# A change to a kernel

A Trainium2 kernel in raw Bass. Each change is traced through the code before it is run; then its result is given, and at the end why.

## The inputs

From the reference program:

~~~python
kernel_name = 'mk_adj_resnorm_d2_adj_r2_4d058d'
~~~

The reference program's inputs, by name, type and shape:

~~~text
x: float32 [3327, 256]
adj: float32 [3327, 3327]
L0_gnn_Wks: float32 [8, 256, 64]
L0_gnn_Wqs: float32 [8, 256, 64]
L0_gnn_Wvs: float32 [8, 256, 64]
L0_gnn_Wo: float32 [8, 64, 256]
L1_gnn_W_sa: float32 [256, 256]
L1_gnn_a_sa: float32 [1, 512]
L1_gnn_W_gcnb: float32 [256, 256]
L1_gnn_b_gcnb: float32 [256]
L1_gnn_Wa: float32 [1, 512]
L1_gnn_ba: float32 [1]
L1_gnn_Wb: float32 [1, 512]
L1_gnn_bb: float32 [1]
~~~

## The kernel

This version passes the check below. Parts that the changes do not touch are left out, as marked.

~~~python
from contextlib import ExitStack
from itertools import zip_longest
import concourse.bass as bass
from concourse import mybir
F32 = mybir.dt.float32
BF16 = mybir.dt.bfloat16
U32 = mybir.dt.uint32
I32 = mybir.dt.int32
ALU = mybir.AluOpType
ACT = mybir.ActivationFunctionType
AX_X = mybir.AxisListType.X
P = 128
# ... lines 13 to 17 left out
ET = 5
# ... lines 19 to 27 left out
    def has(self, k):
        return not isinstance(self.u, int) or 0 <= self.t + k < self.count
# ... lines 30 to 44 left out
        self.eng, self.sem, self.per, self.base, self.n = eng, sem, per, tile.t * per, 0
# ... lines 46 to 57 left out
def sparse_path(nc, dram, scratch, flag, out):
# ... lines 59 to 61 left out
    HK = dram["Wq"].shape[1]
    H = HK // KD
    DC = D // P
    HC = HK // P
# ... lines 66 to 70 left out
    XW = D + 4
    kv_table, x_table = scratch
    assert SW * SEGS == NP and NT % 2 == 0 and NT >= 6
    with ExitStack() as ctx:
        def sb(name, shape, dt=F32):
            return ctx.enter_context(nc.sbuf_tensor(name, shape, dt))
        def sem(name):
            return ctx.enter_context(nc.semaphore(name))
# ... lines 79 to 91 left out
        Q = sb("f_Q", [P, NT, HK])
# ... lines 93 to 103 left out
        ring = sb("f_ring", [P, 2 * ET * 2 * HK])
# ... lines 105 to 110 left out
        with ExitStack() as ph:
# ... lines 112 to 115 left out
            adjb = [ring[:, b * SEGS * SB:(b + 1) * SEGS * SB].rearrange("p (s w) -> p s w", s=SEGS) for b in range(2)]
            w0 = 2 * SEGS * SB
            wqkv = ring[:, w0:w0 + 3 * DC * HK].rearrange("p (w c m) -> p w c m", w=3, c=DC)
            ones8 = sb1("f_ones8", [P, 8])
            xt = [sb1(f"f_xt{b}", [P, DC, P]) for b in range(2)]
            kvrow = [sb1(f"f_kvrow{b}", [P, 2 * HK]) for b in range(2)]
# ... lines 122 to 154 left out
            with nc.Block() as block:
# ... lines 156 to 201 left out
                def _(pe):
                    pe.wait_ge(s_load, 48)
                    pe.wait_ge(s_const, 13)
                    def proj(tl, w):
                        for dc in range(DC):
                            mm = nc.tensor.matmul(Bqkv[w][:, 0:HK], xt[tl.b][:, dc, :], wqkv[:, w, dc, :],
# ... lines 208 to 231 left out
                def _(act):
                    def body(tl):
# ... lines 234 to 240 left out
                        if tl.has(0):
                            wait(act, s_kvout[b], u * 16)
                            act.wait_ge(s_proj, t * 3 + 2)
                            nc.scalar.activation(kvrow[b][:, 0:HK], Bqkv[1][:, 0:HK], ACT.Copy).then_inc(s_pcopy, 1)
                            nc.scalar.activation(flat(Q[:, bass.ds(t, 1), :]), Bqkv[0][:, 0:HK], ACT.Copy,
                                                 scale=KD ** -0.5).then_inc(s_pcopy, 1)
                            act.wait_ge(s_proj, t * 3 + 3)
                            nc.scalar.activation(kvrow[b][:, HK:2 * HK], Bqkv[2][:, 0:HK], ACT.Copy).then_inc(s_pcopy, 1)
                            act.wait_ge(s_pcopy, t * 3 + 3)
                            passed(act)
                            act.dma_start(kv_table[bass.ds(t * P, P), :], kvrow[b][:]).then_inc(s_kvout[b], 16)
                    sweep(act, NT, 2, body)
                @block.vector
                def _(dve):
                    nc.vector.memset(ones8[:], 1.0).then_inc(s_ones, 1)
                    for b in range(2):
                        nc.vector.memset(adjb[b][:, :, SW:SB], 1.0).then_inc(s_ones, 1)
                    dve.wait_ge(s_ones, 3)
                    dve.wait_ge(s_const, 13)
                    def rows(tl):
                        u, b, t = tl.u, tl.b, tl.t
                        wait(dve, s_g, t - 1)
                        wait(dve, s_end, t * 3)
                        dve.wait_ge(s_adj[b], u * 16 + 16)
                        nc.vector.memset(beat[:], 0.0).then_inc(s_beat, 1)
                        for s in range(SEGS):
                            f = nc.vector.max_index(found[:, s * 8:(s + 1) * 8], ones8[:], adjb[b][:, s, :])
                        f.then_inc(s_find, 1)
                    def rows_steps(tl):
                        b, t = tl.b, tl.t
                        step = Chain(dve, s_row, tl, ROWSTEPS)
                        dve.wait_ge(s_find, t + 1)
                        dve.wait_ge(s_beat, t + 1)
                        step(nc.vector.tensor_scalar(valid[:], found[:], float(SW), None, ALU.is_lt), then=False)
                        step(nc.vector.tensor_tensor(G_in[b][:, 0:NS], found[:], seg0[:], ALU.add), then=False)
                        yield
                        dve.wait_ge(s_row, t * ROWSTEPS + 1)
                        step(nc.vector.tensor_tensor_scan(count[:], ones[:, 0:NS], valid[:], 0.0, ALU.mult, ALU.add), then=False)
                        step(nc.vector.tensor_scalar(row(full_all, t, SEGS), valid[:, 7:NS:8], 1.0, None, ALU.mult), then=False)
                        yield
# ... lines 281 to 288 stand in the diff
                        nc.vector.tensor_copy(G_in[b][:, GC - 2:GC - 1], BO[:, 0:1]).then_inc(s_end, 1)
                        nc.vector.tensor_tensor(row(end_all, t), BO[:, 0:1], count[:, NS - 1:NS], ALU.add).then_inc(s_end, 1)
                    def edges_steps(tl):
                        b, t = tl.b, tl.t
                        step = Chain(dve, s_edge, tl, EDGESTEPS)
                        dve.wait_ge(s_gcopy, t + 1)
                        r1 = row(rank1_all, t, ET)
                        step(nc.vector.tensor_tensor(r1, edge1[:], G[:, :, GC - 2], ALU.subtract), then=False)
                        step(nc.vector.tensor_scalar(row(row1_all, t, ET), G[:, :, GC - 1], 1.0, None, ALU.mult), then=False)
                        yield
                        dve.wait_ge(s_edge, t * EDGESTEPS + 1)
                        step(nc.vector.tensor_tensor(pick[:], G[:, :, NS:2 * NS], r1.unsqueeze(2).to_broadcast([P, ET, NS]),
                                                     ALU.is_equal), then=False)
                        yield
                        dve.wait_ge(s_edge, t * EDGESTEPS + 3)
                        step(nc.vector.tensor_tensor(pick[:], pick[:], G[:, :, 0:NS], ALU.mult))
                        step(nc.vector.tensor_reduce(node[:], pick[:], AX_X, ALU.add), then=False)
                        yield
                        dve.wait_ge(s_edge, t * EDGESTEPS + 5)
                        step(nc.vector.scalar_tensor_tensor(out=same[:], in0=row(row1_all, t, ET), scalar=row(tile0, t), in1=node[:],
                                                            op0=ALU.add, op1=ALU.is_equal), then=False)
                        step(nc.vector.tensor_scalar(row(idx_all, t, ET), node[:], OFF, None, ALU.add), then=False)
                        yield
                        dve.wait_ge(s_edge, t * EDGESTEPS + 6)
                        step(nc.vector.tensor_scalar(row(skip_all, t, ET), same[:], NONE, None, ALU.mult), then=False)
                    def body(tl):
                        if tl.has(0):
# ... lines 316 to 323 stand in the diff
        with ExitStack() as ph:
            def pb(name, shape):
                return ph.enter_context(nc.psum_tensor(name, shape, F32))
            def sb2(name, shape, dt=F32):
                return ph.enter_context(nc.sbuf_tensor(name, shape, dt))
            kv = [[ring[:, (b * ET + c) * 2 * HK:(b * ET + c + 1) * 2 * HK] for c in range(ET)] for b in range(2)]
            wo = sb2("f_wo", [P, HC, D])
            own = [sb2(f"f_own{b}", [P, 2 * HK]) for b in range(2)]
            prod = [sb2(f"f_prod{b}", [P, HK]) for b in range(2)]
            score = [sb2(f"f_score{b}", [P, ET, H]) for b in range(2)]
            oscore = [sb2(f"f_oscore{b}", [P, H]) for b in range(2)]
            hot = sb2("f_hot", [P, ET, RANKS])
            spread = sb2("f_spread", [P, ET, H, RANKS])
            absent = sb2("f_absent", [P, RANKS])
            byrank = sb2("f_byrank", [P, H, RANKS])
            top = sb2("f_top", [P, H])
            top1 = sb2("f_top1", [P, H])
            top2 = sb2("f_top2", [P, H])
            expo = sb2("f_expo", [P, (ET + 1) * H])
            prob = [sb2(f"f_prob{b}", [P, (ET + 1) * H]) for b in range(2)]
            pv = [sb2(f"f_pv{c}", [P, HK]) for c in range(ET)]
            opv = [sb2(f"f_opv{b}", [P, HK]) for b in range(2)]
            den = sb2("f_den", [P, H])
            top3 = sb2("f_top3", [P, H, 3], BF16)
            rest = sb2("f_rest2", [P, H])
            ranksum = [sb2(f"f_ranksum{b}", [P, H]) for b in range(2)]
            att = sb2("f_att", [P, HK])
            attn = iota_e[:, 0:HK]
            attT = att
            Bq = [pb(f"f_Bq{b}", [P, 512]) for b in range(2)]
            BM, BE, BO, BT, BR, BS = (pb(n, [P, 512]) for n in ("f_BM", "f_BE", "f_BOut", "f_BT", "f_BR", "f_BS"))
            ident_b = sb2("f_ident_b", [P, P], BF16)
            s_clear = sem("f_clear")
            s_wo = sem("f_wo")
            s_xs = sem("f_xs")
            s_stage = sem("f_stage")
            s_kv = [[sem(f"f_kv{b}{c}") for c in range(ET)] for b in range(2)]
            s_own = [sem(f"f_own{b}") for b in range(2)]
            s_qe = sem("f_qe")
            s_mul = sem("f_mul")
            s_dot = sem("f_dot")
            s_ident_b = sem("f_ident_b")
            s_turned = sem("f_turned")
            s_selT = sem("f_selT")
            s_oprod = sem("f_oprod")
            s_oscore = sem("f_oscore")
            s_hot = sem("f_hot")
            s_byrank = sem("f_byrank")
            s_top = sem("f_top")
            s_rowp = sem("f_rowp")
            s_ranksum = sem("f_ranksum")
            TOP = 10
            s_tope = sem("f_tope")
            s_absent = sem("f_absent")
            s_expo = sem("f_expo")
            s_prob = sem("f_prob")
            s_pvp = sem("f_pvp")
            s_pva = sem("f_pva")
            s_opv = sem("f_opv")
            s_out = sem("f_outp")
            s_att = sem("f_att")
            s_attn = sem("f_attn")
            s_stats = sem("f_stats")
            s_attT = sem("f_attT")
# ... lines 388 to 393 stand in the diff
                @block.sync
                def _(sp):
                    sp.dma_start(wo[:], dram["Wo"].rearrange("(c p) d -> p c d", p=P)).then_inc(s_wo, 16)
                    sp.dma_start(xs[:], x.rearrange("(t p) d -> p t d", p=P)).then_inc(s_xs, 16)
                    def body(tl):
                        wait(sp, s_opv, tl.t - 1)
                        sp.dma_start(own[tl.b][:], kv_table[bass.ds(tl.t * P, P), :]).then_inc(s_own[tl.b], 16)
# ... lines 401 to 407 stand in the diff
                        if c < ON_POOL:
                            wait(pool, s_pvp, (tl.t - 2) * ON_POOL + c + 1)
                        else:
                            wait(pool, s_pva, (tl.t - 2) * (ET - ON_POOL) + c - ON_POOL + 1)
                        passed(pool)
                        pool.indirect_dma_start(
                            out=kv[tl.b][c], out_offset=None, in_=kv_table,
                            in_offset=bass.IndirectOffsetOnAxis(ap=idx[tl.b][:, c:c + 1], axis=0),
                            bounds_check=NP - 1, oob_is_err=False).then_inc(s_kv[tl.b][c], 16)
                    def product(tl, c):
                        b, t = tl.b, tl.t
                        if c == 0:
                            pool.wait_ge(s_prob, t + 1)
                        wait(pool, s_out, (t - 1) * ET + ORDER.index(c) + 1)
                        pool.tensor_tensor(pv[c][:].rearrange("p (h k) -> p h k", h=H),
                                           kv[b][c][:, HK:2 * HK].rearrange("p (h k) -> p h k", h=H),
                                           prob[b][:, c * H:(c + 1) * H].unsqueeze(2).to_broadcast([P, H, KD]),
                                           ALU.mult).then_inc(s_pvp, 1)
                    def own_values(tl):
                        b, t = tl.b, tl.t
                        wait(pool, s_att, (t - 1) * 3)
                        pool.tensor_tensor(opv[b][:].rearrange("p (h k) -> p h k", h=H),
                                           own[b][:, HK:2 * HK].rearrange("p (h k) -> p h k", h=H),
                                           prob[b][:, ET * H:(ET + 1) * H].unsqueeze(2).to_broadcast([P, H, KD]),
                                           ALU.mult).then_inc(s_opv, 1)
                    def own_keys(tl):
                        pool.wait_ge(s_own[tl.b], tl.u * 16 + 16)
                        wait(pool, s_oscore, tl.t * 2)
                        passed(pool)
                        pool.tensor_tensor(own[tl.b][:, 0:HK], flat(Q[:, bass.ds(tl.t, 1), :]), own[tl.b][:, 0:HK], ALU.mult).then_inc(s_oprod, 1)
# ... lines 438 to 443 stand in the diff
                        for c in range(ET):
                            if tl.has(-1) and c < ON_POOL:
                                product(tl.at(-1), c)
                            if tl.has(-1) and c == ON_POOL:
                                own_values(tl.at(-1))
                            if tl.has(1):
                                gather(tl.at(1), c)
                    sweep(pool, NT, 1, body)
                @block.scalar
                def _(act):
                    def stage(tl):
                        nc.scalar.activation(idx[tl.b][:], row(idx_all, tl.t, ET), ACT.Copy)
                        nc.scalar.activation(sel[tl.b][:], row(sel_all, tl.t, EW), ACT.Copy).then_inc(s_stage, 1)
                    def values(q, c):
                        wait(act, s_out, (q.t - 1) * ET + ORDER.index(c) + 1)
                        for h in range(H):
                            a = nc.scalar.activation(pv[c][:, h * KD:(h + 1) * KD],
                                                     kv[q.b][c][:, HK + h * KD:HK + (h + 1) * KD], ACT.Copy,
                                                     scale=prob[q.b][:, c * H + h:c * H + h + 1])
                        a.then_inc(s_pva, 1)
                    nc.scalar.activation(ident_b[:], ident[:], ACT.Copy).then_inc(s_ident_b, 1)
                    stage(Tile(0, 0, NT))
                    def body(tl):
                        if tl.has(-1):
                            q = tl.at(-1)
                            act.wait_ge(s_turned, q.t * 2 + 2)
                            nc.scalar.activation(selT[q.b][:, 4, :], BS[:, 0:P], ACT.Copy).then_inc(s_selT, 1)
                        if tl.has(-2):
                            for c in range(ON_POOL + 1, ET):
                                values(tl.at(-2), c)
                        if tl.has(-3):
                            r = tl.at(-3)
                            wait(act, s_attT, r.t)
                            act.wait_ge(s_att, r.t * 3 + 3)
                            for h in range(H):
                                a = nc.scalar.activation(attn[:, h * KD:(h + 1) * KD], att[:, h * KD:(h + 1) * KD], ACT.Copy,
                                                         scale=den[:, h:h + 1])
# ... lines 481 to 488 left out
                        if tl.has(-3):
                            wait(act, s_res, r.t)
                            act.wait_ge(s_attT, r.t + 1)
                            nc.scalar.activation(attT[:], BT[:, 0:HK], ACT.Copy).then_inc(s_attTc, 1)
# ... lines 493 to 501 left out
                def _(pe):
                    pe.wait_ge(s_wo, 16)
                    def queries(tl, cs):
                        for c in cs:
# ... lines 506 to 508 left out
                            nc.tensor.matmul(Bq[(tl.b * ET + c) % 2][:, 0:HK], sel[tl.b][:, c * P:(c + 1) * P],
                                             flat(Q[:, bass.ds(tl.t, 1), :]), start=True, stop=True).then_inc(s_qe, 1)
                    def sums(tl, ks):
                        for k in ks:
# ... lines 513 to 517 left out
                            nc.tensor.matmul(BO[:, 0:HK], selT[tl.b][:, c, :], pv[c][:], start=k == 0, stop=k == ET - 1).then_inc(s_out, 1)
# ... lines 519 to 539 left out
                                mm = nc.tensor.matmul(BM[:, 0:H * RANKS], selT[q.b][:, c, :], flat(spread[:, c, :, :]),
                                                      start=c == 0, stop=c == ET - 1)
                            mm.then_inc(s_byrank, 1)
                        if tl.has(0):
                            queries(tl, range(2, 3))
                        if tl.has(-2):
                            r = tl.at(-2)
                            wait(pe, s_att, r.t * 3)
                            sums(r, range(0, 2))
                        if tl.has(-1):
                            wait(pe, s_expo, q.t * 2)
                            pe.wait_ge(s_top, q.t * TOP + TOP)
                            for c in range(ET):
                                mm = nc.tensor.matmul(BE[:, c * H * 3:(c + 1) * H * 3], sel_all[:, bass.ds(q.t * EW + c * P, P)],
                                                      flat(top3[:]), start=True, stop=True)
                            mm.then_inc(s_tope, 1)
                        if tl.has(0):
                            queries(tl, range(3, 4))
                        if tl.has(-3):
                            z = tl.at(-3)
                            wait(pe, s_attTc, z.t)
                            pe.wait_ge(s_attn, z.t + 1)
                            for c in range(HC):
                                mm = nc.tensor.transpose(BT[:, c * P:(c + 1) * P], attn[:, c * P:(c + 1) * P], ident[:])
                            mm.then_inc(s_attT, 1)
                        if tl.has(0):
                            queries(tl, range(4, ET))
                            wait(pe, s_selT, tl.t * 2)
                            turn(tl, range(0, 4))
                        if tl.has(-2):
                            sums(r, range(2, ET))
                        if tl.has(-3):
                            wait(pe, s_sum, z.t)
                            pe.wait_ge(s_attTc, z.t + 1)
                            for c in range(HC):
                                mm = nc.tensor.matmul(BR[:, 0:D], attT[:, c * P:(c + 1) * P], wo[:, c, :],
                                                      start=c == 0, stop=c == HC - 1)
                            mm.then_inc(s_res, 1)
# ... lines 578 to 584 stand in the diff
                        dve.wait_ge(s_kv[b][c], tl.u * 16 + 16)
                        wait(dve, s_dot, n - 1)
                        dve.wait_ge(s_qe, n + 1)
                        nc.vector.tensor_tensor(prod[k][:], Bq[k][:, 0:HK], kv[b][c][:, 0:HK], ALU.mult).then_inc(s_mul, 1)
                    def by_head(tl, c):
                        b, t = tl.b, tl.t
                        n, k = t * ET + c, (b * ET + c) % 2
                        dve.wait_ge(s_mul, n + 1)
                        nc.vector.tensor_reduce(score[b][:, c, :], prod[k][:].rearrange("p (h k) -> p h k", h=H), AX_X,
                                                ALU.add).then_inc(s_dot, 1)
                    def own_scores(tl):
                        step = Chain(dve, s_oscore, tl, 2)
                        dve.wait_ge(s_oprod, tl.t + 1)
                        step(nc.vector.tensor_reduce(top1[:], own[tl.b][:, 0:HK].rearrange("p (h k) -> p h k", h=H), AX_X, ALU.add))
                        step(nc.vector.tensor_scalar(oscore[tl.b][:], top1[:], 0.01, None, ALU.add), then=False)
                    def by_rank(tl):
                        step = Chain(dve, s_hot, tl, 3)
                        dve.wait_ge(s_dot, tl.t * ET + ET)
                        wait(dve, s_byrank, tl.t)
                        step(nc.vector.tensor_tensor(score[tl.b][:], score[tl.b][:], row(skip_all, tl.t, ET).unsqueeze(2).to_broadcast([P, ET, H]),
                                                     ALU.add), then=False)
                        step(nc.vector.tensor_tensor(hot[:], row(rank1_all, tl.t, ET).unsqueeze(2).to_broadcast([P, ET, RANKS]),
                                                     iota_r[:].unsqueeze(1).to_broadcast([P, ET, RANKS]), ALU.is_equal))
                        step(nc.vector.tensor_tensor(spread[:], hot[:].unsqueeze(2).to_broadcast([P, ET, H, RANKS]),
                                                     score[tl.b][:].unsqueeze(3).to_broadcast([P, ET, H, RANKS]), ALU.mult), then=False)
                    def maximum(tl):
                        step = Chain(dve, s_top, tl, TOP)
                        wait(dve, s_tope, tl.t)
                        dve.wait_ge(s_oscore, tl.t * 2 + 2)
                        wait(dve, s_prob, tl.t)
                        wait(dve, s_ranksum, tl.t)
                        nc.vector.tensor_scalar(absent[:], iota_r[:], row(deg_all, tl.t), -1e30, ALU.is_gt, ALU.mult).then_inc(s_absent, 1)
                        dve.wait_ge(s_absent, tl.t + 1)
                        dve.wait_ge(s_byrank, tl.t + 1)
                        step(nc.vector.tensor_tensor(byrank[:], BM[:, 0:H * RANKS].rearrange("p (h r) -> p h r", h=H),
                                                     absent[:].unsqueeze(1).to_broadcast([P, H, RANKS]), ALU.add))
                        step(nc.vector.tensor_reduce(top2[:], byrank[:], AX_X, ALU.max))
                        step(nc.vector.tensor_tensor(top[:], top2[:], oscore[tl.b][:], ALU.max))
# ... lines 623 to 647 left out
                    def normalise(tl):
# ... lines 649 to 655 left out
                        step(nc.vector.tensor_tensor(att[:], BO[:, 0:HK], opv[tl.b][:], ALU.add), then=False)
# ... lines 657 to 701 left out
        x2 = Q[:].rearrange("p t m -> p (t m)")[:, 0:NT * XW].rearrange("p (t w) -> p t w", w=XW)
# ... lines 703 to 721 left out
        with ExitStack() as ph:
# ... lines 723 to 732 left out
            over = sb3("f_over", [P, 3])
            over1 = sb3("f_over1", [P, 1])
            BT = [pb(f"f_B3T{b}", [P, 512]) for b in range(2)]
            BN = [pb(f"f_B3N{b}", [P, 512]) for b in range(2)]
            BC = pb("f_B3C", [P, 512])
            BF = pb("f_B3F", [P, 512])
            s_w3 = sem("f_w3")
            s_w4 = sem("f_w4")
            s_init = sem("f_init")
            s_over = sem("f_over")
            s_oversum = sem("f_oversum")
            s_coef = sem("f_coef")
            s_row3 = sem("f_row3")
            s_t3 = sem("f_t3")
            s_tc3 = sem("f_tc3")
            s_xs3 = sem("f_xs3")
            s_n3 = sem("f_n3")
            s_node3 = sem("f_node3")
            s_xout = sem("f_xout")
            s_parts = sem("f_parts")
            rest = sb3("f_rest", [P, NT])
            with nc.Block() as block:
                @block.sync
                def _(sp):
                    loads = ((wsaT[:], dram["W_saT"].rearrange("(c p) n -> p c n", p=P)), (asa[:], dram["a_sa"].rearrange("(c p) n -> p c n", p=P)),
                             (wab[:], dram["Wab"].rearrange("(c p) n -> p c n", p=P)), (bias4[:, 2:4], dram["bab"].partition_broadcast(P)),
                             (wsa[:], dram["W_sa"].rearrange("(c p) n -> p c n", p=P)), (wgcn[:], dram["W_gcn"].rearrange("(c p) n -> p c n", p=P)),
                             (bg_b[:], dram["b_gcn"].partition_broadcast(P)))
                    for k, (dst, src) in enumerate(loads):
                        sp.dma_start(dst, src).then_inc(s_w3 if k < 4 else s_w4, 16)
                    table = x_table.rearrange("(t p) w -> p t w", p=P)
                    for first, last in PARTS:
                        sp.wait_ge(s_node3, last * 2)
                        sp.wait_ge(s_xs3, last)
                        sp.dma_start(table[:, first:last, :], x2[:, first:last, :]).then_inc(s_xout, 16)
                    sp.wait_ge(s_w4, 16 * 3)
                    sp.wait_ge(s_xout, 16 * len(PARTS))
                @block.gpsimd
# ... lines 771 to 776 stand in the diff
                    for dc in range(DC):
                        for oc in range(DC):
                            mm = nc.tensor.matmul(BC[:, dc * 2:dc * 2 + 2], wsaT[:, oc, dc * P:(dc + 1) * P], asa[:, oc, :],
                                                  start=oc == 0, stop=oc == DC - 1)
                    mm.then_inc(s_coef, 1)
                    pe.wait_ge(s_over, 7)
                    nc.tensor.matmul(BF[:, 0:1], ones[:], over1[:], start=True, stop=True).then_inc(s_oversum, 1)
                    pe.wait_ge(s_coef, 3)
                    def body(tl):
                        if tl.has(0):
                            t, b = tl.t, tl.b
                            wait(pe, s_tc3, t - 1)
                            pe.wait_ge(s_row3, t + 1)
                            for dc in range(DC):
                                mm = nc.tensor.transpose(BT[b][:, dc * P:(dc + 1) * P], staged[b][:, dc * P:(dc + 1) * P], ident[:])
                            mm.then_inc(s_t3, 1)
                        if tl.has(-1):
                            q = tl.at(-1)
                            wait(pe, s_node3, q.t * 2 - 2)
                            pe.wait_ge(s_tc3, q.t + 1)
                            for dc in range(DC):
                                mm = nc.tensor.matmul(BN[q.b][:, 0:4], stagedT[q.b][:, dc, :], coef[:, dc, :],
                                                      start=dc == 0, stop=dc == DC - 1)
                            mm.then_inc(s_n3, 1)
                    sweep(pe, NT, 1, body, 2)
                @block.scalar
                def _(act):
                    act.wait_ge(s_var, 1)
                    nc.scalar.activation(std[:], std[:], ACT.Sqrt).then_inc(s_std, 1)
                    def body(tl):
                        t, b = tl.t, tl.b
                        wait(act, s_n3, t - 1)
                        act.wait_ge(s_t3, t + 1)
                        nc.scalar.activation(flat(stagedT[b][:]), BT[b][:, 0:D], ACT.Copy).then_inc(s_tc3, 1)
                        nc.scalar.activation(flat(x2[:, bass.ds(t, 1), 0:D]), staged[b][:], ACT.Copy).then_inc(s_xs3, 1)
                    sweep(act, NT, 0, body, 2)
                @block.vector
                def _(dve):
# ... lines 815 to 825 left out
                    dve.wait_ge(s_init, 2)
                    dve.wait_ge(s_coef, 1)
                    nc.vector.tensor_copy(coef[:, :, 0:2], BC[:, 0:2 * DC].rearrange("p (c k) -> p c k", k=2)).then_inc(s_coef, 1)
                    nc.vector.tensor_copy(coef[:, :, 2:4], wab[:, DC:2 * DC, :]).then_inc(s_coef, 1)
                    def body(tl):
                        if tl.has(0):
                            t, b = tl.t, tl.b
                            wait(dve, s_xs3, t - 1)
                            nc.vector.tensor_scalar(staged[b][:, 0:D], flat(xs[:, bass.ds(t, 1), :]), mv[:, bass.ds(t, 1), 0],
                                                    rstd[:, bass.ds(t, 1)], ALU.subtract, ALU.mult).then_inc(s_row3, 1)
                        if tl.has(-2):
                            q = tl.at(-2)
                            dve.wait_ge(s_n3, q.t + 1)
                            nc.vector.tensor_tensor(flat(node_all[:, bass.ds(q.t, 1), :]), BN[q.b][:, 0:4], bias4[:], ALU.add).then_inc(s_node3, 1)
                            nc.vector.tensor_scalar(x2[:, bass.ds(q.t, 1), D], BN[q.b][:, 1:2], 1.0, None, ALU.mult).then_inc(s_node3, 1)
                    sweep(dve, NT, 2, body, 2)
                    dve.wait_ge(s_over, 8)
                    dve.wait_ge(s_node3, NT * 2)
                    nc.vector.tensor_copy(left3[:, :, 0], node_all[:, :, 0]).then_inc(s_parts, 1)
                    for k in (1, 2):
                        dve.wait_ge(s_parts, 2 * k - 1)
                        nc.vector.tensor_tensor(rest[:], (node_all[:, :, 0], rest[:])[k - 1], left3[:, :, k - 1], ALU.subtract).then_inc(s_parts, 1)
                        dve.wait_ge(s_parts, 2 * k)
                        nc.vector.tensor_copy(left3[:, :, k], rest[:]).then_inc(s_parts, 1)
        with ExitStack() as ph:
            def pb(name, shape):
                return ph.enter_context(nc.psum_tensor(name, shape, F32))
            def sb4(name, shape, dt=F32):
                return ph.enter_context(nc.sbuf_tensor(name, shape, dt))
            xg = [ring[:, b * ET * XW:(b + 1) * ET * XW].rearrange("p (c w) -> p c w", c=ET) for b in range(2)]
            yg = ring[:, 2 * ET * XW:3 * ET * XW].rearrange("p (c w) -> p c w", c=ET)
            ys = xs
            arg = sb4("f_arg", [P, ET])
            live = sb4("f_live", [P, ET])
            left = sb4("f_left", [P, ET])
            esum = sb4("f_esum", [P, 1])
            zs = sb4("f_zs", [P, 2 * D])
            zT = sb4("f_zT", [P, 4, P])
            gate = sb4("f_gate", [P, 2])
# ... lines 865 to 871 stand in the diff
            s_left = sem("f_left")
            s_arg = sem("f_arg")
            s_w = sem("f_w")
            s_yg = sem("f_yg")
            s_z1 = sem("f_z14")
            s_z = sem("f_z4")
            s_zs = sem("f_zs")
            s_zT = sem("f_zT")
            s_zTc = sem("f_zTc")
            s_f = sem("f_f")
            s_gz = sem("f_gz")
            s_ge = sem("f_ge")
            s_fin = sem("f_fin")
            s_y = sem("f_y")
            s_ye = sem("f_ye")
            s_ylast = sem("f_ylast")
            s_ylast2 = sem("f_ylast2")
            s_shift = sem("f_shift")
            BY_DVE = NT * 2 // 3
            s_out = sem("f_out")
            s_fin2 = sem("f_fin2")
            s_stats = sem("f_stats4")
            FIN = 3
            with nc.Block() as block:
                @block.sync
                def _(sp):
                    out_t = out.rearrange("(t p) d -> p t d", p=P)
                    cuts = (0, BY_DVE // 2, BY_DVE, (BY_DVE + NT) // 2, NT)
                    for k in (0, 2, 1, 3):
                        first, last = cuts[k:k + 2]
                        if k < 2:
                            sp.wait_ge(s_ylast, last)
                        else:
                            sp.wait_ge(s_ylast2, last - BY_DVE)
                        sp.dma_start(out_t[:, first:last, :], ys[:, first:last, :]).then_inc(s_out, 16)
# ... lines 907 to 913 stand in the diff
                        pool.wait_ge(s_idx, tl.t + 1)
                        passed(pool)
                        for c in range(ET):
                            pool.indirect_dma_start(
                                out=xg[tl.b][:, c, :], out_offset=None, in_=x_table,
                                in_offset=bass.IndirectOffsetOnAxis(ap=idx[tl.b][:, c:c + 1], axis=0),
                                bounds_check=NP - 1, oob_is_err=False).then_inc(s_xg[tl.b][c], 16)
                    gathers(Tile(0, 0, NT))
                    gathers(Tile(0, 1, NT))
                    def body(tl):
                        if tl.has(2):
                            gathers(tl.at(2))
                    sweep(pool, NT, 0, body)
                @block.scalar
                def _(act):
                    def stage_idx(tl):
                        nc.scalar.activation(idx[tl.b][:], row(idx_all, tl.t, ET), ACT.Copy).then_inc(s_idx, 1)
                    stage_idx(Tile(0, 0, NT))
                    stage_idx(Tile(0, 1, NT))
                    def body(tl):
                        if tl.has(0):
                            wait(act, s_z, tl.t)
                            act.wait_ge(s_arg, tl.t * 5 + 5)
                            nc.scalar.activation(yg[:, :, D], arg[:], ACT.Exp, scale=-1.0).then_inc(s_w, 1)
                        if tl.has(-2):
                            r = tl.at(-2)
                            act.wait_ge(s_gz, r.t + 1)
                            nc.scalar.activation(gate[:], gate[:], ACT.Tanh, scale=0.5).then_inc(s_ge, 1)
                        if tl.has(-1):
                            q = tl.at(-1)
                            wait(act, s_f, q.t)
                            act.wait_ge(s_zT, q.t + 1)
                            nc.scalar.activation(flat(zT[:]), BZT[:], ACT.Copy).then_inc(s_zTc, 1)
                        if tl.has(-2):
                            act.wait_ge(s_y, r.t + 1)
                            nc.scalar.activation(yt[:], yt[:], ACT.Tanh, scale=0.5).then_inc(s_ye, 1)
                        if tl.has(2):
# ... lines 951 to 959 left out
                def _(pe):
                    def body(tl):
                        u, b, t = tl.u, tl.b, tl.t
                        if tl.has(0):
                            wait(pe, s_arg, t * 5 - 4)
                            for c in range(ET):
                                mm = nc.tensor.matmul(BE[:, c * 3:(c + 1) * 3], sel_all[:, bass.ds(t * EW + c * P, P)],
                                                      flat(left3[:, bass.ds(t, 1), :]), start=True, stop=True)
                            mm.then_inc(s_left, 1)
                            wait(pe, s_zs, t * 4)
                            pe.wait_ge(s_selT, t + 1)
                            for c in range(ET):
                                pe.wait_ge(s_xg[b][c], HAD + u * 16 + 16)
                                mm = nc.tensor.matmul(B1[:, 0:D], selT[b][:, c, :], xg[b][:, c, 0:D], start=c == 0, stop=c == ET - 1)
                            mm.then_inc(s_z1, 1)
                        if tl.has(-1):
                            q = tl.at(-1)
                            pe.wait_ge(s_zs, q.t * 4 + 4)
                            wait(pe, s_zTc, q.t)
                            for k in range(2 * DC):
                                mm = nc.tensor.transpose(BZT[:, k * P:(k + 1) * P], zs[:, k * P:(k + 1) * P], ident[:])
                            mm.then_inc(s_zT, 1)
                        if tl.has(0):
                            for c in range(ET):
                                pe.wait_ge(s_yg, t * ET + c + 1)
                                mm = nc.tensor.matmul(B2[:, 0:D + 1], selT[b][:, c, :], yg[:, c, 0:D + 1], start=c == 0, stop=c == ET - 1)
                            mm.then_inc(s_z, 1)
                        if tl.has(-1):
                            pe.wait_ge(s_zTc, q.t + 1)
                            wait(pe, s_y, q.t)
                            for dc in range(DC):
                                nc.tensor.matmul(BR[:, 0:D], zT[:, DC + dc, :], wsa[:, dc, :], start=dc == 0, stop=dc == DC - 1)
                            for dc in range(DC):
                                nc.tensor.matmul(BR[:, D:2 * D], zT[:, dc, :], wgcn[:, dc, :], start=dc == 0, stop=dc == DC - 1)
                            for dc in range(DC):
                                mm = nc.tensor.matmul(BA[:, 0:2], zT[:, dc, :], wab[:, dc, :], start=dc == 0, stop=dc == DC - 1)
                            mm.then_inc(s_f, 1)
# ... lines 997 to 1003 stand in the diff
                                                iota_i[:].unsqueeze(1).to_broadcast([P, ET, P]), ALU.is_equal).then_inc(s_selT, 1)
                    def weights(tl):
                        b, t = tl.b, tl.t
                        step = Chain(dve, s_arg, tl, 5)
                        dve.wait_ge(s_left, t + 1)
                        wait(dve, s_w, t)
                        step(nc.vector.tensor_reduce(left[:], BE[:, 0:ET * 3].rearrange("p (c k) -> p c k", k=3), AX_X, ALU.add), then=False)
                        step(nc.vector.tensor_scalar(live[:], row(row1_all, t, ET), 1.0, None, ALU.is_ge), then=False)
                        for c in range(ET):
                            dve.wait_ge(s_xg[b][c], HAD + tl.u * 16 + 16)
                        dve.wait_ge(s_arg, t * 5 + 1)
                        step(nc.vector.tensor_tensor(arg[:], left[:], xg[b][:, :, D], ALU.add))
                        step(nc.vector.tensor_tensor(arg[:], arg[:], live[:], ALU.mult))
                        step(nc.vector.scalar_tensor_tensor(out=arg[:], in0=arg[:], scalar=0.01, in1=arg[:], op0=ALU.mult, op1=ALU.max),
                             then=False)
                    def weighted(tl):
                        b, t = tl.b, tl.t
                        dve.wait_ge(s_w, t + 1)
                        for c in range(ET):
                            nc.vector.tensor_scalar(yg[:, c, 0:D], xg[b][:, c, 0:D], yg[:, c, D:D + 1], None, ALU.mult).then_inc(s_yg, 1)
                    def take_sums(tl):
                        t = tl.t
                        step = Chain(dve, s_zs, tl, 4)
                        dve.wait_ge(s_z, t + 1)
                        wait(dve, s_zT, t)
                        step(nc.vector.tensor_scalar(esum[:], B2[:, D:D + 1], 1e-5, None, ALU.add), then=False)
                        step(nc.vector.tensor_copy(zs[:, 0:D], B1[:, 0:D]), then=False)
                        dve.wait_ge(s_zs, t * 4 + 1)
                        step(nc.vector.reciprocal(esum[:], esum[:]))
                        step(nc.vector.tensor_scalar(zs[:, D:2 * D], B2[:, 0:D], esum[:, 0:1], None, ALU.mult), then=False)
                    def gates(tl):
                        t = tl.t
                        step = Chain(dve, s_fin, tl, FIN)
                        wait(dve, s_fin, t * FIN)
                        wait(dve, s_fin2, t * 2)
                        dve.wait_ge(s_f, t + 1)
                        nc.vector.tensor_tensor(gate[:], BA[:, 0:2], flat(node_all[:, bass.ds(t, 1), 2:4]), ALU.add).then_inc(s_gz, 1)
# ... lines 1041 to 1087 left out
def dense_path(nc, x, xT, adj, Wq, Wk, Wv, Wo, W_sa, W_saT, a_sa, W_gcn, b_gcn, Wab, bab, out):
    NP, D = x.shape
    NT = NP // P
    HK = Wq.shape[1]
    KD = 64
    NHP = HK // P
# ... lines 1094 to 1111 left out
        def sem(name):
            return ctx.enter_context(nc.semaphore(name))
# ... lines 1114 to 1546 left out
def adj_resnorm(nc, x, xT, adj, Wq, Wk, Wv, Wo, W_sa, W_saT, a_sa, W_gcn, b_gcn, Wab, bab, out):
    NP, D = x.shape
    HK = Wq.shape[1]
    kv_table = nc.dram_tensor("kv_table", (NP, 2 * HK), F32, kind="Internal").ap()
# ... lines 1551 to 1591 left out
~~~

## The check

Each version is built for the chip and then run in the instruction-level simulator with its race detector on. The run must end, and the outputs must be finite and agree with the reference within bounds. A version can fail by a data race, a semaphore race, a deadlock, NaN or inf, wrong values, a read of memory that it has not written, or a refusal by the build. The simulator fills memory that was never written with NaN and refuses most reads of bytes that still belong to an earlier tile.

## Change 1, to the kernel above

~~~diff
--- before.py
+++ after.py
@@ -281,8 +281,7 @@
                         dve.wait_ge(s_row, t * ROWSTEPS + 3)
                         step(nc.vector.tensor_scalar(row(deg_all, t), count[:, NS - 1:NS], 1.0, None, ALU.mult), then=False)
                         step(nc.vector.tensor_tensor(G_in[b][:, NS:2 * NS], count[:], valid[:], ALU.mult), then=False)
-                    def offsets(tl):
-                        b, t = tl.b, tl.t
+                        yield
                         dve.wait_ge(s_off, t + 1)
                         wait(dve, s_sel, t - 1)
                         nc.vector.tensor_tensor(end2[b][:], BO[:, 0:1], count[:, NS - 1:NS], ALU.add).then_inc(s_end, 1)
@@ -316,8 +315,6 @@
                             rows(tl)
                         for _ in zip_longest(rows_steps(tl) if tl.has(0) else (), edges_steps(tl.at(-2)) if tl.has(-2) else ()):
                             pass
-                        if tl.has(0):
-                            offsets(tl)
                     sweep(dve, NT, 2, body)
                     dve.wait_ge(s_edge, NT * EDGESTEPS)
                     dve.wait_ge(s_end, NT * 3)
@@ -388,6 +385,7 @@
             s_attTc = sem("f_attTc")
             s_res = sem("f_res")
             s_sum = sem("f_sum")
+            CLEAR = ET * HK
             ON_POOL = 3
             ORDER = (0, 3, 1, 4, 2)
             with nc.Block() as block:
@@ -401,7 +399,7 @@
                     sweep(sp, NT, 0, body)
                 @block.gpsimd
                 def _(pool):
-                    pool.memset(ring[:, ET * 2 * HK:], 0.0).then_inc(s_clear, 1)
+                    pool.memset(ring[:, CLEAR:ET * 2 * HK], 0.0).then_inc(s_clear, 1)
                     def gather(tl, c):
                         if c == 0:
                             pool.wait_ge(s_stage, tl.t + 1)
@@ -438,6 +436,7 @@
                     pool.wait_ge(s_clear, 2)
                     for c in range(ET):
                         gather(Tile(0, 0, NT), c)
+                    pool.wait_ge(s_clear, 3)
                     def body(tl):
                         if tl.has(0):
                             own_keys(tl)
@@ -578,7 +577,8 @@
                     sweep(pe, NT, 3, body)
                 @block.vector
                 def _(dve):
-                    nc.vector.memset(ring[:, 0:ET * 2 * HK], 0.0).then_inc(s_clear, 1)
+                    nc.vector.memset(ring[:, 0:CLEAR], 0.0).then_inc(s_clear, 1)
+                    nc.vector.memset(ring[:, ET * 2 * HK:], 0.0).then_inc(s_clear, 1)
                     def times_keys(tl, c):
                         b, t = tl.b, tl.t
                         n, k = t * ET + c, (b * ET + c) % 2
@@ -771,6 +771,7 @@
                 def _(pool):
                     pool.memset(bias4[:, 0:2], 0.0).then_inc(s_init, 1)
                     pool.memset(x2[:, :, D + 1:XW], 0.0).then_inc(s_init, 1)
+                    pool.memset(ring[:, 0:3 * ET * XW], 0.0).then_inc(s_init, 1)
                 @block.tensor
                 def _(pe):
                     pe.wait_ge(s_w3, 16 * 4)
@@ -865,7 +866,6 @@
             shift = sb4("f_shift", [P, NT])
             yt = sb4("f_yt", [P, D])
             BE, B1, B2, BZT, BR, BA = (pb(n, [P, 512]) for n in ("f_4E", "f_41", "f_42", "f_4T", "f_4R", "f_4A"))
-            s_clear = sem("f_clear4")
             s_idx = sem("f_idx4")
             s_xg, HAD = s_kv, NT // 2 * 16
             s_selT = sem("f_selT4")
@@ -907,7 +907,6 @@
                     sp.wait_ge(s_out, 64)
                 @block.gpsimd
                 def _(pool):
-                    pool.wait_ge(s_clear, 1)
                     def gathers(tl):
                         wait(pool, s_z1, tl.t - 1)
                         wait(pool, s_yg, (tl.t - 1) * ET)
@@ -997,7 +996,6 @@
                     sweep(pe, NT, 1, body)
                 @block.vector
                 def _(dve):
-                    nc.vector.memset(ring[:, 0:3 * ET * XW], 0.0).then_inc(s_clear, 1)
                     def build_selT(tl):
                         wait(dve, s_z, tl.t - 1)
                         nc.vector.tensor_tensor(selT[tl.b][:], row(row1_all, tl.t, ET).unsqueeze(2).to_broadcast([P, ET, P]),
~~~

### Trace

1. The diff, hunk by hunk.
 - Hunk 1 replaces `def offsets(tl)` by a `yield` inside `rows_steps`. The offset code touches `s_off`, `s_sel`, `s_end`, `BO`, `end2`, `G_in`, `end_all`, `count`.
 - Hunk 2 drops the `offsets(tl)` call after the `zip_longest` loop.
 - Hunk 3 adds `CLEAR = ET * HK`.
 - Hunk 4 moves the Pool memset to `ring[:, CLEAR:ET * 2 * HK]`, incrementing `s_clear`.
 - Hunk 5 adds `pool.wait_ge(s_clear, 3)` after the tile 0 gathers.
 - Hunk 6 splits the Vector clear into `ring[:, 0:CLEAR]` and `ring[:, ET * 2 * HK:]`, each incrementing `s_clear`.
 - Hunk 7 adds a Pool memset of `ring[:, 0:3 * ET * XW]` on `s_init` in the third phase.
 - Hunks 8 to 10 remove the fourth phase's `s_clear`, its Pool wait and its Vector memset.

2. Hunk 1, names. Does the moved body still have its names? `rows_steps` opens with `b, t = tl.b, tl.t`, the same pair that `offsets` set. `BO`, `count` and `end2` come from the enclosing scope. The names resolve.

3. Hunk 1, order. `rows_steps` now has four segments and `edges_steps` has six. For t = 0 and 1 there are no edges, so the emitted order is what it was. For t = 2 the order is R1 E1 R2 E2 R3 E3 R4 E4 E5 E6, where R4 is the offset code. Formerly R4 came last. `zip_longest` drains both generators, so nothing is dropped. For the two trips after the last tile only edges run, as before.

4. Data under the new order. R4 reads `count` and `BO`, and writes `end2[b]`, `G_in[b]` and `end_all`. E4 to E6 use `row1_all`, `tile0`, `node`, `same`, `idx_all` and `skip_all`. No printed operand is shared. `count` is rewritten only by R2 of the next tile, and `rows` waits `wait(dve, s_end, t * 3)` first. R4 still reads `count` after `s_off` has reached t + 1; the write that fills it precedes R3's `s_row` wait. `G_in` is handed on by `s_end`, still attached to its writer.

5. Could the earlier `dve.wait_ge(s_off, t + 1)` deadlock at t = 2, with E4 to E6 of tile 0 now behind it? That would need the TensorE offset matmul for tile 2 to sit behind a wait on `s_edge` values 5 to 7 or on something made from them. The TensorE body of this phase and the end of its loop are left out, so the cycle can be neither shown nor excluded. The printed lines show the offset depending on row counts, not edges. This stays a residual risk.

6. Hunks 3, 4 and 6, coverage. `ring` has 2 * ET * 2 * HK = 20 HK elements per partition. Vector clears [0, 5HK) and [10HK, 20HK); Pool clears [5HK, 10HK). The union is the whole ring without overlap, so no byte of `kv` stays unwritten when out-of-bounds rows are skipped. An fp32 memset in SBUF is legal on both engines.

7. Who lets the first gathers go? The Pool stream is: memset P of [5HK, 10HK), increment; `pool.wait_ge(s_clear, 2)`; five gathers of tile 0; `pool.wait_ge(s_clear, 3)`. The Vector stream is: D1 of [0, 5HK), increment; D2 of [10HK, 20HK), increment. Before the change there were two increments in all, so the value 2 meant both had happened. Now there are three. The value 2 can be made by P and D1, or by D1 and D2. D1 precedes D2 on the Vector queue, so D1 is always in, but P is not.

8. Does the case without P matter? Tile 0 gathers write `kv[0][c]` at [2c·HK, 2(c+1)·HK). For c = 0 and 1 that is [0, 4HK), all D1's. For c = 2 it is [4HK, 6HK), half of it P's; c = 3 and 4 are wholly P's. If D1 and D2 complete first, the wait passes while P may still be writing zeros over the destination of a gather.

9. Does Pool program order close that? P is issued earlier on the same engine as the DMA, but issue is not completion. The Trainium skill's page "GPSIMD Engine Reference" states that consecutive Pool instructions are no barrier between the Q7 cores, and that completion gates only what waits on the semaphore. The descriptors are generated by two cores, while P is carried out by all eight. `passed(pool)` between the wait and the DMA is defined in lines left out; in other uses it follows waits and names no clear semaphore. Nothing printed waits specifically for P before the gathers.

10. Would timing hide it? Vector has 15HK elements to set and Pool 5HK, so P most likely ends first, and data in a normal run would be right. The wait is still one that different increments from unordered engines can meet, which is the thing a semaphore checker looks at, whichever order the run takes.

11. Hunk 5. The value 3 needs all of P, D1 and D2. It stands before `sweep(pool, ...)`, so tile 1's gathers into [10HK, 20HK) come after D2. That one is sound. No cycle: Vector's memsets wait on nothing.

12. Hunk 7, counts. `s_init` now gets three Pool increments, and Vector waits `dve.wait_ge(s_init, 2)`. All the printed increments come from one engine's FIFO queue, so 2 means `bias4` and the `x2` tail. Whether Vector also increments it, in lines 815 to 825, is not shown. Here the ambiguity does not arise on the printed lines.

13. Hunk 7, memory. Does anything in phase three use `ring`? The printed code uses `x2` (over `Q`), `xs`, `staged` and `stagedT`; the definitions of the last two are left out. Phase two's reads of `kv` finish before the earlier block ends. Phase three prints no wait for the third increment, and phase four relies on the block boundary. That same boundary carries `left3` from Vector's last copy to TensorE with no semaphore in either stream, so it must order engine completion, and the Pool memset is ordered likewise before phase four.

14. Hunks 8 to 10. The removed `s_clear` had one waiter, the removed Pool line. The cleared range 3 * ET * XW is the same and covers `xg[0]`, `xg[1]` and `yg`. Nothing printed still names the removed semaphore in phase four; the outer `s_clear` would otherwise be the name, and it has no further use.

15. Weighing. The clears of phase four and the reordered offsets look sound on what is printed, the latter with an unseen TensorE part. The certain defect is `pool.wait_ge(s_clear, 2)` at the start of phase two: three increments from two unordered engines, any pair with D1 satisfying it. It exists on every schedule as an ambiguous wait, while the overlap of P with gathers 2 to 4 is only its possible consequence. The forecast is a semaphore race, with a data race on the ring as the second reading.

Verdict before the run: it fails with a semaphore race (chance of passing: 6 in 100).

### Result

The version failed with a semaphore race.

~~~text
SemaphoreRace: Pool (I-936) waits for semaphore $123 f_clear >= 2, which can be met by Pool (I-933) (incremented it to 1), DVE (I-2337) (incremented it to 2) and also by DVE (I-2337) (incremented it to 2), DVE (I-2338) (incremented it to 3): on hardware the wait may pass after either.
~~~

## Trying a fix

Step 7 found it: I-936 is `pool.wait_ge(s_clear, 2)`; I-933 is the Pool memset, I-2337 Vector's `ring[:, 0:CLEAR]`, I-2338 its `ring[:, ET * 2 * HK:]`. The third increment, 2 to 3, can replace Pool's, so it needs its own semaphore.

~~~diff
--- before.py
+++ after.py
@@ -352,4 +352,5 @@
             ident_b = sb2("f_ident_b", [P, P], BF16)
             s_clear = sem("f_clear")
+            s_far = sem("f_clear_far")
             s_wo = sem("f_wo")
             s_xs = sem("f_xs")
@@ -437,5 +438,5 @@
                     for c in range(ET):
                         gather(Tile(0, 0, NT), c)
-                    pool.wait_ge(s_clear, 3)
+                    pool.wait_ge(s_far, 1)
                     def body(tl):
                         if tl.has(0):
@@ -579,5 +580,5 @@
                 def _(dve):
                     nc.vector.memset(ring[:, 0:CLEAR], 0.0).then_inc(s_clear, 1)
-                    nc.vector.memset(ring[:, ET * 2 * HK:], 0.0).then_inc(s_clear, 1)
+                    nc.vector.memset(ring[:, ET * 2 * HK:], 0.0).then_inc(s_far, 1)
                     def times_keys(tl, c):
                         b, t = tl.b, tl.t
~~~

`s_clear` again has two increments, both needed for 2, so tile 0's gathers follow the clears of their half; `s_far` alone releases tile 1's. The added semaphore replaces the removed `f_clear4`, so the count is that of the passing kernel. What remains is what the first fault may hide: the early `s_off` wait against left-out TensorE lines, and the ring memset of phase three beside left-out buffers. Passing is likely. Chance of passing: 80 in 100.

The patched version passed the check.

The run confirms that separate semaphores remove the ambiguity; the patched version was not run on a chip. It cures the fault and gives up no part of the change: tile 0's gathers still need not wait for the upper half's clear. "`s_far` alone releases tile 1's" is false: `gather` also waits on `s_stage`. No run tested the reordered offsets or the phase three memset alone.

## Why change 1 failed

The message reports a broken rule: an increment that a wait does not count, but that can meet it in place of one that it counts, must be ordered after the wait or after the increments that it counts. Vector's second increment was ordered after neither the wait nor Pool's increment. Before the change each engine gave one, so 2 meant both. Whether late Pool zeros could overwrite gathered rows in `kv[0][2]` to `kv[0][4]` on a chip was not run; Vector would have to finish both memsets first.

The trace in hindsight. Step 7 decided it; steps 8 and 9 gave a possible consequence. Step 3 is false in "`edges_steps` has six": it has four `yield` lines, so five segments, and the t = 2 order ends at E4 E5. Steps 4 and 5 carry this on with "E4 to E6"; it is E4 and E5. Step 5's "`s_edge` values 5 to 7" should be 6 to 8. Step 5 rested on left-out TensorE lines, so its "The printed lines show the offset depending on row counts" has no support: no printed line increments `s_off` or writes the offset into `BO`. Step 12 rested on left-out Vector lines; on the printed lines the third `s_init` increment is safe, being ordered after the two that the wait counts. Step 13 inferred the block boundary's ordering from unguarded `left3` reads; its "no semaphore in either stream" is false, since Vector's last `left3` copy increments `s_parts`, though TensorE's printed phase four stream does not wait on it. The patched version keeps the reordered offsets and the phase three memset and passes, which settles those doubts for the simulator and not for a chip.

To carry over. When a semaphore gains an increment, as here by splitting a clear, go through every wait on it: an increment that the wait does not count, but that can meet it in place of one that it counts, must be ordered after the wait or after the increments that it counts. If it is ordered after neither, it may stand in for one of them; a semaphore of its own is one cure.
